# A change to a kernel

A Trainium2 kernel in raw Bass for eight cores. Each change is traced through the code before it is run; then its result is given, and at the end why.

## The inputs

From the reference program:

~~~python
kernel_name = 'mk_sandwich_d1_jaxref_2048_ee11a4'
def setup_inputs(seed: int = 0):
    np.random.seed(seed)
    _w = jnp.asarray
    def _L0_attn_setup():
        import jax, jax.numpy as jnp
        import numpy as np
        B, T, C = (4, 4096, 2048)
        def _scan_op(a, bb):
            g_i, v_i = a
            g_j, v_j = bb
            return (g_j * g_i, g_j * v_i + v_j)
        key = jax.random.key(seed)
        k1, k2 = jax.random.split(key)
        x = jax.random.normal(k1, (B, T, C), dtype=jnp.float32)
        W = jax.random.normal(k2, (2 * C, C), dtype=jnp.float32) * (1.0 / np.sqrt(C))
        b = jnp.zeros((2 * C,), dtype=jnp.float32)
        return {'x': x, 'W': W, 'b': b}
    _L0_attn_in = _L0_attn_setup()
    def _L0_ffn_setup():
        import jax, jax.numpy as jnp
        import numpy as np
        B, S, D, H = (8, 4096, 2048, 5120)
        def ternarize_weight(w):
            abs_mean = jnp.maximum(jnp.mean(jnp.abs(w)), 1e-05)
            thr = 0.7 * abs_mean
            one = jnp.ones((), dtype=w.dtype)
            q = jnp.where(w > thr, one, jnp.where(w < -thr, -one, jnp.zeros((), dtype=w.dtype)))
            return w + jax.lax.stop_gradient(q * abs_mean - w)
        key = jax.random.key(seed)
        k1, k2, k3 = jax.random.split(key, 3)
        x = jax.random.normal(k1, (B, S, D), dtype=jnp.float32)
        w_fc = jax.random.normal(k2, (H, D), dtype=jnp.float32) / np.sqrt(D).astype(np.float32)
        w_proj = jax.random.normal(k3, (D, H), dtype=jnp.float32) / np.sqrt(H).astype(np.float32)
        return {'x': x, 'w_fc': w_fc, 'w_proj': w_proj}
    _L0_ffn_in = _L0_ffn_setup()
    _d = {
        "L0_attn_x": _L0_attn_in["x"],
        "L0_attn_W": _L0_attn_in["W"],
        "L0_attn_b": _L0_attn_in["b"],
        "L0_ffn_w_fc": _L0_ffn_in["w_fc"],
        "L0_ffn_w_proj": _L0_ffn_in["w_proj"],
    }
    _x0 = _d["L0_attn_x"]
    _d["L0_attn_x"] = jax.random.normal(jax.random.fold_in(jax.random.key(seed), 1), (16, 2048, 2048), dtype=_x0.dtype)
    del _x0
    return _d
~~~

## The kernel

This version passes the check below.

~~~python
import contextlib
import numpy as np
import concourse.bass as bass
import concourse.mybir as mybir
from concourse.bass_utils import run_bass_kernel_spmd
F32 = mybir.dt.float32
BF16 = mybir.dt.bfloat16
FP8 = mybir.dt.float8e4
AF = mybir.ActivationFunctionType
ALU = mybir.AluOpType
AX = mybir.AxisListType
T, C, D, H = 4096, 2048, 4096, 5120
SEQ = 2048
EPS = 1e-5
P = 128
KC = C // P
NP = C // P
CHA = 256
NA = T // CHA
TA = CHA // P
CHF = 512
NF = T // CHF
TF = CHF // P
HT = H // P
NCB = C // 512
HG = 2
NW = 5
NST = 4
NPC = 5
HH = HT // 2
NS = 14
NZ = 7
QDT = FP8
class Line:
    def __init__(self, sem):
        self.sem, self.n, self.todo, self.seen = sem, 0, [], {}
    def wait(self, *marks):
        for m in marks:
            if m is None:
                continue
            if isinstance(m, list):
                self.wait(*m)
                continue
            sem, v = m
            if self.seen.get(sem.name, 0) >= v:
                continue
            self.seen[sem.name] = v
            self.todo.append(lambda e, sem=sem, v=v: e.wait_ge(sem, v))
    def do(self, f, *marks):
        self.wait(*marks)
        self.n += 1
        sem = self.sem
        self.todo.append(lambda e: f(e).then_inc(sem, 1))
        return (sem, self.n)
    def quiet(self, f, *marks):
        self.wait(*marks)
        self.todo.append(f)
    def dma(self, slot, f, *marks):
        self.wait(*marks)
        slot.n += 16
        sem, n = slot.sem, slot.n
        self.todo.append(lambda e: f(e).then_inc(sem, 16))
        return (sem, n)
    def play(self, e):
        for f in self.todo:
            f(e)
class Slot:
    def __init__(self, sem):
        self.sem, self.n = sem, 0
class op:
    @staticmethod
    def activation(*a, **k):
        return lambda e: e.activation(*a, **k)
    @staticmethod
    def bn_aggr(*a, **k):
        return lambda e: e.bn_aggr(*a, **k)
    @staticmethod
    def bn_stats(*a, **k):
        return lambda e: e.bn_stats(*a, **k)
    @staticmethod
    def copy(*a, **k):
        return lambda e: e.copy(*a, **k)
    @staticmethod
    def dma_start(*a, **k):
        return lambda e: e.dma_start(*a, **k)
    @staticmethod
    def matmul(*a, **k):
        return lambda e: e.matmul(*a, **k)
    @staticmethod
    def memset(*a, **k):
        return lambda e: e.memset(*a, **k)
    @staticmethod
    def scalar_tensor_tensor(*a, **k):
        return lambda e: e.scalar_tensor_tensor(*a, **k)
    @staticmethod
    def tensor_copy(*a, **k):
        return lambda e: e.tensor_copy(*a, **k)
    @staticmethod
    def tensor_reduce(*a, **k):
        return lambda e: e.tensor_reduce(*a, **k)
    @staticmethod
    def tensor_scalar(*a, **k):
        return lambda e: e.tensor_scalar(*a, **k)
    @staticmethod
    def tensor_tensor(*a, **k):
        return lambda e: e.tensor_tensor(*a, **k)
    @staticmethod
    def tensor_tensor_scan(*a, **k):
        return lambda e: e.tensor_tensor_scan(*a, **k)
    @staticmethod
    def transpose(*a, **k):
        return lambda e: e.transpose(*a, **k)
def build_program():
    nc = bass.Bass("TRN2", target_bir_lowering=False)
    x_d = nc.dram_tensor("x", [T // P, P, C], F32, kind="ExternalInput").ap()
    w_d = nc.dram_tensor("W", [NP, 2, 2, P, 8 * P], F32, kind="ExternalInput").ap()
    bT_d = nc.dram_tensor("bT", [P, D // P], F32, kind="ExternalInput").ap()
    wfc_d = nc.dram_tensor("wfc", [HT, 2, P, 8 * P], F32, kind="ExternalInput").ap()
    wpj_d = nc.dram_tensor("wpj", [2, HH, 2, P, 2 * 512], F32, kind="ExternalInput").ap()
    id32_d = nc.dram_tensor("id32", [P, P], F32, kind="ExternalInput").ap()
    out_d = nc.dram_tensor("out", [T // P, P, C], F32, kind="ExternalOutput").ap()
    x1_d = nc.dram_tensor("x1_s", [T // P, P, C], F32).ap()
    qfc_d = nc.dram_tensor("qfc_s", [HT, P, KC * P], QDT).ap()
    xh_d = nc.dram_tensor("xh_s", [T // P, P, C], BF16).ap()
    w7_d = nc.dram_tensor("w7_s", [7, P, 2, HH, 512], QDT).ap()
    h_d = nc.dram_tensor("h_s", [T // P, P, HT * P], BF16).ap()
    est = contextlib.ExitStack()
    sem = lambda n: est.enter_context(nc.semaphore(n))
    slots = lambda n, k: [Slot(sem(f"{n}{i}")) for i in range(k)]
    with est:
        PE, DVE, ACT, POOL, SP = (Line(sem("s_" + n)) for n in ("pe", "dve", "act", "pool", "sp"))
        def sb(stack, n, s, d):
            return stack.enter_context(nc.sbuf_tensor(n, s, d))
        bT = sb(est, "bT_sb", [P, D // P], F32)
        id32 = sb(est, "id32_sb", [P, P], F32)
        mhalf = sb(est, "mhalf", [P, 1], F32)
        def columns(name, names, w):
            t = sb(est, name, [P, w * len(names)], F32)
            return {n: t[:, w * i:w * i + w] for i, n in enumerate(names)}
        amc = columns("amc", ("am_fc", "thr_fc", "nthr_fc", "am_pj", "thr_pj", "nthr_pj", "amsq_pj", "red"), 1)
        acc = sb(est, "acc", [P, 80], F32)
        st1 = sb(est, "st1", [P, 24], F32)
        st2 = sb(est, "st2", [P, 24], F32)
        st4 = [st1, st2]
        sm = columns("sm", ("mv1", "mv2", "mv3", "mv4"), 2)
        s1 = columns("s1", ("ve1", "rs1", "nm1", "ve2", "rs2", "ve3", "rs3", "nm3", "ve4", "rs4", "sc4", "bs4"), 1)
        nm2 = sb(est, "nm2", [P, T // P], F32)
        cm = contextlib.ExitStack()
        xin = sb(cm, "xin", [P, C], F32)
        xn = sb(cm, "xn", [P, C], BF16)
        slab = [sb(cm, f"slab{i}", [P, 1024], F32) for i in range(3)]
        xr = sb(cm, "xr", [P, C], F32)
        qst = [sb(cm, f"qst{i}", [P, 1024], QDT) for i in range(3)]
        xn3 = sb(cm, "xn3", [P, C], BF16)
        cm.close()
        cp = contextlib.ExitStack()
        xb = [sb(cp, f"xb{i}", [P, C // 2], F32) for i in range(2)]
        y = [sb(cp, f"y{i}", [P, C], F32) for i in range(2)]
        hs1 = sb(cp, "hs1", [P, HH, P], BF16)
        pc_b = [sb(cp, f"pc{i}", [P, HH, P], BF16) for i in range(3, NPC)]
        cp.close()
        cw = contextlib.ExitStack()
        sb(cw, "gap0", [P, 12 * 1024], FP8)
        xr2 = sb(cw, "xr2", [P, C], F32)
        sb(cw, "gap1", [P, 12 * 1024], FP8)
        NX = 4
        hTx = sb(cw, "hTx", [P, NX, CHA], F32)
        cw.close()
        cf = contextlib.ExitStack()
        wx1 = sb(cf, "wx1", [P, 4, 3, 1024], QDT)
        sb(cf, "gap2", [P, 12 * 1024], FP8)
        hst_b = [sb(cf, f"hst_b{i}", [P, TF, HG, P], BF16) for i in range(NST)]
        wx2 = sb(cf, "wx2", [P, 1, 3, 1024], QDT)
        cf.close()
        sb(est, "below", [P, 39 * 1024], FP8)
        psA = [est.enter_context(nc.psum_tensor(f"psA{i}", [P, 512], F32)) for i in range(4)]
        psB = est.enter_context(nc.psum_tensor("psB", [P, 2048], F32))
        bankA = [t[:, :] for t in psA]
        bankB = [psB[:, i * 512:(i + 1) * 512] for i in range(4)]
        ra = contextlib.ExitStack()
        wt = sb(ra, "wt", [P, NP, 2, KC * P], BF16)
        xnT = [sb(ra, f"xnT{i}", [P, KC, CHA], BF16) for i in range(2)]
        gt = [sb(ra, f"gt{i}", [P, CHA], F32) for i in range(2)]
        NHT = 21
        hTr = sb(ra, "hTr", [P, NHT, CHA], F32)
        ra.close()
        rf = contextlib.ExitStack()
        xn1T0 = sb(rf, "xn1T0", [P, KC, CHF], BF16)
        zb = [sb(rf, f"zb{i}", [P, CHF], F32) for i in range(NZ)]
        wq = sb(rf, "wq", [P, HT, KC * P], QDT)
        xn1T1 = sb(rf, "xn1T1", [P, KC, CHF], BF16)
        q4 = [sb(rf, f"q4_{i}", [P, 4, 512], QDT) for i in range(2)]
        q5 = [sb(rf, f"q5_{i}", [P, 5, 512], QDT) for i in range(2)]
        tx = sb(rf, "tx", [P, KC // 2, CHF // 2], BF16)
        wx0 = sb(rf, "wx0", [P, 9, 3, 1024], QDT)
        rf.close()
        xn1T = [xn1T0, xn1T1]
        wx = [t[:, g] for t, n in ((wx0, 9), (wx1, 4), (wx2, 1)) for g in range(n)]
        rh = contextlib.ExitStack()
        sb(rh, "gap3", [P, 126 * 1024], FP8)
        hst_a = [sb(rh, f"hst_a{i}", [P, TF, HG, P], BF16) for i in range(NST)]
        rh.close()
        rp = contextlib.ExitStack()
        pc = [sb(rp, f"pc{i}", [P, HH, P], BF16) for i in range(3)] + pc_b
        hs0 = sb(rp, "hs0", [P, HH, P], BF16)
        w7 = {}
        w7_half = lambda m, c: w7.__setitem__((m, c), sb(rp, f"w7_{m}{c}", [P, HH, 512], QDT))
        w7_half(6, 1)
        for m in (3, 4, 1, 2):
            w7_half(m, 0)
            w7_half(m, 1)
        w7_half(6, 0)
        sb(rp, "gap4", [P, 6 * 1024], FP8)
        for m in (5, 7):
            w7_half(m, 0)
            w7_half(m, 1)
        rp.close()
        hsum = [hs0, hs1]
        d_c = slots("d_c", 1)[0]
        d_xh = slots("d_xh", 1)[0]
        d_w = slots("d_slab", NW)
        d_xin = slots("d_xin", 1)[0]
        d_tr = slots("d_tr", 2)
        d_xr = slots("d_xr", 2)
        d_xb = slots("d_xb", 2)
        d_st = slots("d_st", 2)
        d_q7 = slots("d_q7", 2)
        d_q = slots("d_q", 3)
        d_wq = slots("d_wq", 10)
        d_wp = slots("d_wp", 7)
        d_hs = slots("d_hs", NST)
        d_pc = slots("d_pc", NPC)
        SP.dma(d_c, op.dma_start(out=bT[:, :], in_=bT_d[:, :]))
        t_const = SP.dma(d_c, op.dma_start(out=id32[:, :], in_=id32_d[:, :]))
        t_half = DVE.do(op.memset(mhalf[:, :], -0.5))
        ring = {"at": 0, "of": 4}
        bank_free = {("A", i): None for i in range(4)} | {("B", i): None for i in range(4)}
        wt_read = {}
        x1_mark = {}
        def next_bank():
            n = ring["at"] % ring["of"]
            ring["at"] += 1
            return ("AB"[n // 4], n % 4), (bankA + bankB)[n]
        xnT_mark = {k: [] for k in range(NA)}
        xnT_free = [None, None]
        xn1T_mark = {q: [] for q in range(NF)}
        xn1T_free = [None, None]
        free = {"xin": None, "xn": None, "nm1": None, "rs1": None, "rs2": None,
                "xn3": None, "nm3": None, "mv1": None, "mv3": None, "xr": None, "rs4": None, "sc4": None, "bs4": None}
        def scaling(n, st, src, t_in):
            mv, ve, rs, nm = sm[f"mv{n}"], s1[f"ve{n}"], s1[f"rs{n}"], s1[f"nm{n}"]
            for j in range(4):
                t = DVE.do(op.bn_stats(st[:, 6 * j:6 * j + 6], src[:, 512 * j:512 * j + 512]), t_in)
            t = DVE.do(op.bn_aggr(mv, st[:, :]), t, free[f"mv{n}"])
            DVE.do(op.tensor_scalar(out=ve, in0=mv[:, 1:2], scalar1=EPS, scalar2=None, op0=ALU.add), t)
            t = DVE.do(op.tensor_scalar(out=mv[:, 0:1], in0=mv[:, 0:1], scalar1=-1.0, scalar2=None, op0=ALU.mult), t)
            t = POOL.do(op.tensor_tensor(out=rs, in0=ve, in1=mhalf[:, :], op=ALU.pow), t, t_half, free[f"nm{n}"])
            t = POOL.do(op.tensor_tensor(out=nm, in0=mv[:, 0:1], in1=rs, op=ALU.mult), t)
            free[f"mv{n}"] = t
            return t
        def ln_stats(src, t_in):
            return scaling(1, st1, src, t_in)
        def ln_norm(src, t, out=None):
            free["nm1"] = t = ACT.do(op.activation(
                out=(xn if out is None else out)[:, :], in_=src[:, :], func=AF.Identity,
                bias=s1["nm1"], scale=s1["rs1"]), t, free["xn"] if out is None else None)
            return t
        def ln_transpose(n, t):
            k, tt = divmod(n, TA)
            t = SP.dma(d_tr[k % 2], op.dma_start(out=xnT[k % 2][:, :, tt * P:(tt + 1) * P], in_=xn[:, :],
                                                 transpose=True), t, xnT_free[k % 2])
            free["xn"] = t
            xnT_mark[k].append(t)
        def ln_load(n):
            return SP.dma(d_xin, op.dma_start(out=xin[:, :], in_=x_d[n]), free["xin"])
        def rows():
            t_in = ln_load(TA)
            yield
            for n in range(TA, T // P):
                t = ln_stats(xin, t_in)
                yield
                t = ln_norm(xin, t)
                free["xin"] = t
                yield
                if n + 1 < T // P:
                    t_in = ln_load(n + 1)
                yield
                ln_transpose(n, t)
                yield
        xh_mark = {}
        def x3_load(q, tiles=range(TF)):
            for tt in tiles:
                n = q * TF + tt
                xn1T_mark[q].append(SP.dma(d_tr[q % 2], op.dma_start(
                    out=xn1T[q % 2][:, :, tt * P:(tt + 1) * P], in_=xh_d[n], transpose=True),
                    xh_mark[n], xn1T_free[q % 2]))
        qfc_mark = {}
        stage = [s[:, :] for s in slab] + [xr[:, 0:1024], xr[:, 1024:2048]]
        slab_free = [None] * NW
        q_free = [None] * 3
        nslab = [0]
        def slab_load(src, n=3):
            i = nslab[0] % n
            nslab[0] += 1
            t = SP.dma(d_w[i], op.dma_start(out=stage[i], in_=src), slab_free[i])
            return i, t
        acc_free, acc_end = [None], [None]
        phase = [""]
        half = [False]
        def abs_pass(srcs):
            phase[0] = "abs"
            ahead = []
            for n in range(len(srcs)):
                while len(ahead) < min(3, len(srcs) - n):
                    ahead.append(slab_load(srcs[n + len(ahead)]))
                i, t = ahead.pop(0)
                acc_end[0] = slab_free[i] = ACT.do(op.activation(out=stage[i], in_=stage[i], func=AF.Abs,
                                                    accum_out=acc[:, n:n + 1]), t, acc_free[0])
                yield
        def tern_pass(srcs, thr, dst, marks):
            phase[0] = "tern"
            ahead = []
            def lower(n, i, t):
                return ACT.do(op.activation(out=qst[n % 3][:, :], in_=stage[i], func=AF.Sign, scale=1.0 - 2.0 ** -24,
                                            bias=thr, saturate=False), t, q_free[n % 3])
            def store(n, t):
                q_free[n % 3] = marks[n] = SP.dma(d_q[n % 3], op.dma_start(out=dst(n), in_=qst[n % 3][:, :]), t)
            done = None
            for n in range(len(srcs)):
                while len(ahead) < min(3, len(srcs) - n):
                    ahead.append(slab_load(srcs[n + len(ahead)]))
                i, t = ahead.pop(0)
                k = n % 3
                t = lower(n, i, t)
                if done is not None:
                    store(n - 1, done)
                half[0] = True
                yield
                half[0] = False
                slab_free[i] = done = DVE.do(op.scalar_tensor_tensor(
                    out=qst[k][:, :], in0=stage[i], scalar=thr, in1=qst[k][:, :],
                    op0=ALU.is_gt, op1=ALU.min, saturate=False), t)
                yield
            store(len(srcs) - 1, done)
        def mean_abs(n, am, thr, nthr):
            t = DVE.do(op.tensor_reduce(out=amc["red"][:, :], in_=acc[:, 0:n], axis=AX.X, op=ALU.add),
                       acc_end[0])
            acc_free[0] = t
            ones = stage[0][:, 0:P]
            t = DVE.do(op.memset(ones, 1.0), slab_free[0])
            yield
            yield
            yield
            key, bank = next_bank()
            slab_free[0] = t = PE.do(op.matmul(bank[:, 0:1], ones, amc["red"][:, :], start=True, stop=True),
                                     t, bank_free[key])
            yield
            t = DVE.do(op.tensor_scalar(out=amc[am][:, :], in0=bank[:, 0:1], scalar1=1.0 / (H * C),
                                        scalar2=EPS, op0=ALU.mult, op1=ALU.max), t)
            bank_free[key] = t
            t = DVE.do(op.tensor_scalar(out=amc[thr][:, :], in0=amc[am][:, :], scalar1=0.7,
                                        scalar2=None, op0=ALU.mult), t)
            t = DVE.do(op.tensor_scalar(out=amc[nthr][:, :], in0=amc[thr][:, :], scalar1=-1.0,
                                        scalar2=None, op0=ALU.mult), t)
            DVE.wait(t)
            ACT.wait(t)
        def prep_fc():
            fcs = [wfc_d[ht, k] for ht in range(HT) for k in range(2)]
            yield from abs_pass(fcs)
            yield from mean_abs(80, "am_fc", "thr_fc", "nthr_fc")
            yield from tern_pass(fcs, amc["thr_fc"][:, :],
                                 lambda n: qfc_d[n // 2][:, (n % 2) * 1024:(n % 2 + 1) * 1024], qfc_mark)
        q7_free = [[], []]
        q7_done = []
        def prep_pj(start):
            pjs = [wpj_d[c, g, s] for c in range(2) for g in range(HH) for s in range(2)]
            yield from abs_pass(pjs)
            yield from mean_abs(80, "am_pj", "thr_pj", "nthr_pj")
            t = DVE.do(op.tensor_scalar(out=amc["amsq_pj"][:, :], in0=amc["am_pj"][:, :],
                                        scalar1=amc["am_pj"][:, :], scalar2=None, op0=ALU.mult))
            DVE.wait(t, start)
            ACT.wait(start)
            phase[0] = "tern"
            ahead = []
            def q4_half(n):
                return q4[(n // 2) % 2][:, 2 * (n % 2):2 * (n % 2) + 2, :].rearrange("p a n -> p (a n)")
            def lower(n, i, t):
                return ACT.do(op.activation(out=q4_half(n), in_=stage[i], func=AF.Sign, scale=1.0 - 2.0 ** -24,
                                            bias=amc["thr_pj"][:, :], saturate=False), t, *q7_free[(n // 2) % 2])
            def store(u, t):
                k, c, g = u % 2, u // HH, u % HH
                SP.dma(d_q7[k], op.dma_start(out=w7_d[0:2, :, c, g, :].rearrange("a p n -> p a n"),
                                             in_=q4[k][:, 0::3, :]), t)
                q7_free[k] = [SP.dma(d_q7[k], op.dma_start(
                    out=w7_d[2:7, :, c, g, :].rearrange("a p n -> p a n"), in_=q5[k][:, :, :]), t)]
            done = low = None
            for n in range(len(pjs)):
                if done is not None:
                    store(n // 2 - 1, done)
                    done = None
                while len(ahead) < min(3, len(pjs) - n):
                    ahead.append(slab_load(pjs[n + len(ahead)]))
                i, t = ahead.pop(0)
                k, h = (n // 2) % 2, n % 2
                dst = q4_half(n)
                if low is None:
                    low = lower(n, i, t)
                t = DVE.do(op.scalar_tensor_tensor(
                    out=dst, in0=stage[i], scalar=amc["thr_pj"][:, :], in1=dst,
                    op0=ALU.is_gt, op1=ALU.min, saturate=False), low)
                slab_free[i] = t
                half[0] = True
                yield
                half[0] = False
                if h == 1:
                    DVE.do(op.tensor_tensor(out=q5[k][:, 0:2, :], in0=q4[k][:, 0::2, :], in1=q4[k][:, 1::2, :],
                                            op=ALU.add, saturate=False), t, *q7_free[k])
                    DVE.do(op.tensor_tensor(out=q5[k][:, 2:4, :], in0=q4[k][:, 0:2, :], in1=q4[k][:, 2:4, :],
                                            op=ALU.subtract, saturate=False))
                    done = DVE.do(op.tensor_tensor(out=q5[k][:, 4, :], in0=q4[k][:, 0, :], in1=q4[k][:, 3, :],
                                                   op=ALU.add, saturate=False))
                if ahead:
                    low = lower(n + 1, *ahead[0])
                yield
            store(2 * HH - 1, done)
            q7_done.extend(q7_free[0] + q7_free[1])
        w_mark = {}
        w_todo = [(j, r, k) for j in range(NP) for r in range(2) for k in range(2)]
        w_ahead = []
        def w_prefetch(n, depth):
            while len(w_ahead) < min(depth, len(w_todo) - n):
                a = w_todo[n + len(w_ahead)]
                w_ahead.append(slab_load(w_d[a[0], a[1], a[2]], NW))
        def w_load():
            for n, (j, r, k) in enumerate(w_todo):
                w_prefetch(n, NW)
                i, t = w_ahead.pop(0)
                dst = wt[:, j, r, k * 1024:(k + 1) * 1024]
                if r == 0:
                    t = DVE.do(op.tensor_copy(out=dst, in_=stage[i]), t)
                else:
                    t = ACT.do(op.copy(out=dst, in_=stage[i]), t)
                slab_free[i] = t
                w_mark[j, r, k] = t
                if k == 1:
                    yield
        hT_mark = {}
        hT_free = [None] * (NHT + NX)
        gt_free = [None, None]
        gt_at, ngt = {}, [0]
        def hid(k, j):
            n = k * NP + j
            return NHT + n if n < NX else (n - NX) % NHT
        def hT(k, j, a, b):
            i = hid(k, j)
            return hTr[:, i, a:b] if i < NHT else hTx[:, i - NHT, a:b]
        def gemm1(k, j):
            key, bank = next_bank()
            PE.wait(bank_free[key], *xnT_mark[k])
            for role in range(2):
                if k == 0:
                    PE.wait(w_mark[j, role, 0], w_mark[j, role, 1])
                for ct in range(KC):
                    f = op.matmul(
                        bank[:, role * CHA:(role + 1) * CHA], wt[:, j, role, ct * P:(ct + 1) * P],
                        xnT[k % 2][:, ct, :], start=(ct == 0), stop=(ct == KC - 1))
                    if role == 1 and ct == KC - 1:
                        t = PE.do(f)
                    else:
                        PE.quiet(f)
            wt_read[j] = t
            if j == NP - 1:
                xnT_free[k % 2] = t
            return key, bank, t
        def scan(k, j, key, bank, t):
            n, i = ngt[0] % 2, hid(k, j)
            ngt[0] += 1
            if k % (SEQ // CHA) == 0:
                init, t0 = 0.0, None
            else:
                init, t0 = hT(k - 1, j, CHA - 1, CHA), hT_mark[k - 1, j]
            ACT.do(op.activation(out=gt[n][:, :], in_=bank[:, 0:CHA], func=AF.Sigmoid,
                                 bias=bT[:, j:j + 1]), t, t_const, gt_free[n])
            t = ACT.do(op.activation(out=hT(k, j, 0, CHA), in_=bank[:, CHA:2 * CHA], func=AF.Tanh,
                                     bias=bT[:, NP + j:NP + j + 1]), hT_free[i])
            bank_free[key] = t
            t = DVE.do(op.tensor_tensor_scan(
                out=hT(k, j, 0, CHA), data0=gt[n][:, :], data1=hT(k, j, 0, CHA), initial=init,
                op0=ALU.mult, op1=ALU.add), t, t0)
            gt_free[n] = t
            hT_mark[k, j] = t
        t_trans = {}
        def trans(k, tt, pairs):
            for j in pairs:
                i = hid(k, j)
                PE.wait(hT_mark[k, j], *(bank_free["B", b] for b in range(4)), t_const)
                t = PE.do(op.transpose(
                    psB[:, j * P:(j + 1) * P], hT(k, j, tt * P, (tt + 1) * P), id32[:, :]))
                t_trans[k, tt] = t
                if tt == TA - 1:
                    hT_free[i] = t
        class Back:
            def __init__(self, k):
                self.k, self.t, self.buf, self.t_x = k, {}, {}, {}
            def x(self, tt):
                row = self.k * TA + tt
                other = self.k == 0 and tt == 1
                self.buf[tt] = xr2 if other else xr
                before = slab_free[0:2] if other else [free["xr"], slab_free[3], slab_free[4]]
                self.t_x[tt] = POOL.dma(d_xr[other], op.dma_start(out=self.buf[tt][:, :], in_=x_d[row]), *before)
            def s(self, tt):
                for j in range(4):
                    tb = DVE.do(op.bn_stats(st2[:, 6 * j:6 * j + 6], psB[:, 512 * j:512 * j + 512]),
                                t_trans[self.k, tt])
                t = DVE.do(op.bn_aggr(sm["mv2"][:, :], st2[:, :]), tb)
                t = DVE.do(op.tensor_scalar(out=s1["ve2"][:, :], in0=sm["mv2"][:, 1:2], scalar1=EPS,
                                            scalar2=None, op0=ALU.add), t)
                self.t[tt] = POOL.do(op.tensor_tensor(out=s1["rs2"][:, :], in0=s1["ve2"][:, :], in1=mhalf[:, :],
                                                      op=ALU.pow), t, t_half, free["rs2"])
            def t_(self, tt):
                buf = self.buf[tt]
                row = self.k * TA + tt
                self.tn = DVE.do(op.scalar_tensor_tensor(
                    out=nm2[:, row:row + 1], in0=sm["mv2"][:, 0:1], scalar=-1.0, in1=s1["rs2"][:, :],
                    op0=ALU.mult, op1=ALU.mult), self.t[tt])
                t = DVE.do(op.scalar_tensor_tensor(
                    out=buf[:, :], in0=psB[:, :], scalar=s1["rs2"][:, :], in1=buf[:, :],
                    op0=ALU.mult, op1=ALU.add), self.t_x[tt])
                for b in range(4):
                    bank_free["B", b] = t
                free["rs2"] = self.t[tt] = t
                x1_mark[row] = POOL.dma(d_st[buf is xr2], op.dma_start(out=x1_d[row], in_=buf[:, :]), t)
            def s3(self, tt):
                self.t[tt] = scaling(3, st2, self.buf[tt], self.t[tt])
            def n3(self, tt):
                row, buf = self.k * TA + tt, self.buf[tt]
                t = ACT.do(op.activation(out=xn3[:, :], in_=buf[:, :], func=AF.Identity,
                                         bias=s1["nm3"][:, :], scale=s1["rs3"][:, :]),
                           self.t[tt], free["xn3"])
                free["nm3"] = t
                free["xn3"] = xh_mark[row] = POOL.dma(d_xh, op.dma_start(out=xh_d[row], in_=xn3[:, :]), t)
                if buf is xr2:
                    slab_free[0] = slab_free[1] = [x1_mark[row], t]
                else:
                    free["xr"] = [x1_mark[row], t]
        wq_mark = {}
        hst_free = [[] for _ in range(NST)]
        h_mark = {q: [] for q in range(NF)}
        nhst, nz = [0], [0]
        z_free = [None] * NZ
        fc_read, wx_mark = {}, {}
        st_end = [None]
        def wq_load(g):
            wq_mark[g] = SP.dma(
                d_wq[g], op.dma_start(out=wq[:, 4 * g:4 * g + 4, :], in_=qfc_d[4 * g:4 * g + 4].rearrange("a p c -> p a c")),
                wt_read[4 + g], *(qfc_mark[8 * g + m] for m in range(8)))
        def z_next():
            i = nz[0] % NZ
            nz[0] += 1
            return i
        def hst_next():
            i = nhst[0] % NST
            nhst[0] += 1
            return i
        def hst_of(q, i):
            return (hst_b if q else hst_a)[i]
        def h_store(q, i, ht, t):
            m = POOL.dma(d_hs[i], op.dma_start(
                out=h_d[q * TF:(q + 1) * TF, :, ht * P:(ht + HG) * P].rearrange("a p c -> p a c"),
                in_=hst_of(q, i)[:, :, :, :].rearrange("p a s b -> p a (s b)")), t)
            hst_free[i] = [m]
            h_mark[q].append(m)
        at = {}
        def fc(q, ht):
            key, bank = next_bank()
            PE.wait(bank_free[key], wq_mark[ht // 4], *xn1T_mark[q])
            for ct in range(KC):
                f = op.matmul(bank, wq[:, ht, ct * P:(ct + 1) * P], xn1T[q % 2][:, ct, :],
                              start=(ct == 0), stop=(ct == KC - 1))
                if ct == KC - 1:
                    t = PE.do(f)
                else:
                    PE.quiet(f)
            fc_read[ht] = t
            z = z_next()
            t = ACT.do(op.activation(out=zb[z][:, :], in_=bank, func=AF.Relu, scale=amc["am_fc"][:, :]),
                       t, z_free[z])
            bank_free[key] = t
            if ht % HG == 0:
                at["hst"] = hst_next()
            i = at["hst"]
            t = ACT.do(op.activation(out=hst_of(q, i)[:, :, ht % HG, :],
                                     in_=zb[z][:, :].rearrange("p (a b) -> p a b", a=TF),
                                     func=AF.Square), t, *hst_free[i])
            z_free[z] = t
            if ht % HG == HG - 1:
                h_store(q, i, ht - 1, t)
        K2, T2 = KC // 2, CHF // 2
        def wq_of(g, r, c):
            return wq[:, g + HH * (r - 1), (c - 1) * K2 * P:c * K2 * P]
        def wx_make(g, *marks):
            DVE.wait(wq_mark[g // 4], wq_mark[(g + HH) // 4], *marks)
            for n, (a, b) in enumerate((((1, 1), (2, 2)), ((1, 1), (1, 2)), ((2, 1), (2, 2)))):
                t = DVE.do(op.tensor_tensor(out=wx[g][:, n, :], in0=wq_of(g, *a), in1=wq_of(g, *b), op=ALU.add,
                                            saturate=False))
            wx_mark[g] = t
        def wx_place(g):
            DVE.do(op.tensor_tensor(out=wq_of(g, 1, 2), in0=wq_of(g, 1, 2), in1=wq_of(g, 2, 2), op=ALU.subtract,
                                    saturate=False), wx_mark[g], fc_read[g + HH])
            wx_mark[g] = DVE.do(op.tensor_tensor(out=wq_of(g, 2, 1), in0=wq_of(g, 1, 1), in1=wq_of(g, 2, 1),
                                                 op=ALU.subtract, saturate=False))
        def w_operand(g, m, ct):
            c = slice(ct * P, (ct + 1) * P)
            if m in (1, 5, 2):
                return wx[g][:, {1: 0, 5: 1, 2: 2}[m], c]
            return wq_of(g, *{3: (1, 1), 4: (2, 2), 7: (1, 2), 6: (2, 1)}[m])[:, c]
        def b_of(x, r, c):
            return x[:, (r - 1) * K2:r * K2, (c - 1) * T2:c * T2]
        t_mark = {}
        def t_make(q):
            x, o = xn1T[q % 2], xn1T[(q + 1) % 2]
            at["t"] = {3: b_of(o, 1, 1), 1: b_of(o, 1, 2), 7: b_of(o, 2, 1), 4: b_of(o, 2, 2), 6: tx[:, :, :],
                       5: b_of(x, 2, 2), 2: b_of(x, 1, 1)}
            DVE.wait(fc_read[HT - 1], st_end[0], *xn1T_mark[q])
            for m, a, b, o in ((3, (1, 2), (2, 2), ALU.subtract), (1, (1, 1), (2, 2), ALU.add),
                               (7, (2, 1), (2, 2), ALU.add), (4, (2, 1), (1, 1), ALU.subtract),
                               (6, (1, 1), (1, 2), ALU.add)):
                t_mark[q, m] = DVE.do(op.tensor_tensor(out=at["t"][m], in0=b_of(x, *a), in1=b_of(x, *b), op=o))
        def seven(q, g):
            zi, zm = {}, {}
            hs = {1: hst_next(), 2: hst_next()}
            h_part = {1: 0, 2: 0}
            def put(r, c, bank, t):
                zi[r, c] = z = z_next()
                zm[r, c] = ACT.do(op.copy(out=zb[z][:, :], in_=bank), t, z_free[z])
                return zm[r, c]
            def add(r, c, bank, t, how="add"):
                z = zb[zi[r, c]][:, :]
                a, b, o = {"add": (z, bank, ALU.add), "sub": (z, bank, ALU.subtract), "rsub": (bank, z, ALU.subtract)}[how]
                zm[r, c] = DVE.do(op.tensor_tensor(out=z, in0=a, in1=b, op=o), t, zm[r, c])
                return zm[r, c]
            def finish(r, c):
                z, i = zi[r, c], hs[r]
                t = ACT.do(op.activation(out=zb[z][:, :], in_=zb[z][:, :], func=AF.Relu, scale=amc["am_fc"][:, :]),
                           zm[r, c])
                t = ACT.do(op.activation(
                    out=hst_of(q, i)[:, 2 * c - 2:2 * c, :, :].rearrange("p a s b -> p s a b"),
                    in_=zb[z][:, :].rearrange("p (s a b) -> p s a b", s=2, a=2), func=AF.Square), t, *hst_free[i])
                z_free[z] = t
                h_part[r] += 1
                if h_part[r] == 2:
                    h_store(q, i, g + HH * (r - 1), t)
            for m in (5, 2, 3, 1, 7, 4, 6):
                key, bank = next_bank()
                PE.wait(bank_free[key], t_mark.get((q, m)), wx_mark[g], wx_mark[g + 1])
                for s in range(2):
                    for ct in range(K2):
                        f = op.matmul(bank[:, s * T2:(s + 1) * T2], w_operand(g + s, m, ct), at["t"][m][:, ct, :],
                                      start=(ct == 0), stop=(ct == K2 - 1))
                        if s == 1 and ct == K2 - 1:
                            t = PE.do(f)
                        else:
                            PE.quiet(f)
                if m == 5:
                    put(1, 2, bank, t)
                    bank_free[key] = put(1, 1, bank, t)
                if m == 2:
                    put(2, 1, bank, t)
                    bank_free[key] = put(2, 2, bank, t)
                if m == 3:
                    add(1, 2, bank, t)
                    bank_free[key] = add(2, 2, bank, t, "rsub")
                    finish(1, 2)
                if m == 1:
                    add(1, 1, bank, t, "rsub")
                    bank_free[key] = add(2, 2, bank, t)
                if m == 7:
                    bank_free[key] = add(1, 1, bank, t)
                if m == 4:
                    add(1, 1, bank, t)
                    bank_free[key] = add(2, 1, bank, t)
                    finish(1, 1)
                    finish(2, 1)
                if m == 6:
                    bank_free[key] = add(2, 2, bank, t, "sub")
                    finish(2, 2)
                yield
            st_end[0] = t
        NPR = T // P // 2
        w7_mark = {}
        W7_AT = {2: 0, 5: 1, 6: 2, 7: 3, 4: 4, 3: 5, 1: 6}
        pc_free = []
        a_at, a_mark = {}, {}
        s_free, s_mark, nsum = [[], []], {}, [0]
        y_free = [[], []]
        xb_free, xb_mark, nxb = [None, None], {}, [0]
        st4_free = [None, None]
        def w7_load(m, *marks):
            for c in range(2):
                w7_mark[m] = SP.dma(d_wp[m - 1], op.dma_start(out=w7[m, c][:, :, :], in_=w7_d[W7_AT[m]][:, c]),
                                    *marks, *q7_done)
        def a_load(p, r, c):
            i, marks = pc_free.pop(0)
            t = 2 * p + r - 1
            a_at[p, r, c] = i
            a_mark[p, r, c] = SP.dma(d_pc[i], op.dma_start(
                out=pc[i][:, :, :], in_=h_d[t][:, (c - 1) * HH * P:c * HH * P].rearrange("p (a b) -> p a b", a=HH)),
                *marks, *h_mark[t // TF])
        def a_of(p, rc):
            return pc[a_at[p, rc // 10, rc % 10]]
        def a_sum(p, m, a, b, o):
            i = nsum[0] % 2
            nsum[0] += 1
            t = DVE.do(op.tensor_tensor(out=hsum[i][:, :, :], in0=a_of(p, a)[:, :, :], in1=a_of(p, b)[:, :, :], op=o),
                       a_mark[p, a // 10, a % 10], a_mark[p, b // 10, b % 10], *s_free[i])
            s_mark[p, m] = (i, t)
            return t
        def product(p, m, use):
            raw = {3: 11, 4: 22}.get(m)
            if raw:
                lhs = a_of(p, raw)
                PE.wait(a_mark[p, raw // 10, raw % 10])
            else:
                i, t = s_mark[p, m]
                lhs = hsum[i]
                PE.wait(t)
            PE.wait(w7_mark[m])
            for c in range(2):
                key, bank = next_bank()
                PE.wait(bank_free[key])
                for ht in range(HH):
                    f = op.matmul(bank, lhs[:, ht, :], w7[m, c][:, ht, :], start=(ht == 0), stop=(ht == HH - 1))
                    if ht == HH - 1:
                        t = PE.do(f)
                    else:
                        PE.quiet(f)
                bank_free[key] = use(c, bank, t)
            if not raw:
                s_free[i] = [t]
            return t
        y_mark = {}
        def y_at(r, h, c):
            return y[r - 1][:, ((h - 1) * 2 + c) * 512:((h - 1) * 2 + c + 1) * 512]
        def y_set(r, h, c, bank, t):
            y_mark[r, h, c] = ACT.do(op.copy(out=y_at(r, h, c), in_=bank), t, *y_free[r - 1])
            return y_mark[r, h, c]
        def y_add(r, h, c, bank, t, how="add", last=False):
            a, b, o = {"add": (bank, y_at(r, h, c), ALU.add), "sub": (y_at(r, h, c), bank, ALU.subtract),
                       "rsub": (bank, y_at(r, h, c), ALU.subtract)}[how]
            m = DVE.do(op.tensor_tensor(out=y_at(r, h, c), in0=a, in1=b, op=o), t, y_mark[r, h, c])
            y_mark[r, h, c] = m
            if last:
                n = (h - 1) * 2 + c
                y_mark[r, h, c] = DVE.do(op.bn_stats(st4[r - 1][:, 6 * n:6 * n + 6], y_at(r, h, c)), m, st4_free[r - 1])
            return m
        def use3(c, bank, t):
            y_set(1, 2, c, bank, t)
            return y_set(2, 2, c, bank, t)
        def use1(c, bank, t):
            m = y_set(1, 1, c, bank, t)
            DVE.wait(m)
            return y_add(2, 2, c, bank, t)
        def use5(c, bank, t):
            y_add(1, 2, c, bank, t, last=True)
            return y_add(1, 1, c, bank, t, "sub")
        def use7(c, bank, t):
            return y_add(1, 1, c, bank, t)
        def use4(c, bank, t):
            m = y_set(2, 1, c, bank, t)
            DVE.wait(m)
            return y_add(1, 1, c, bank, t, "sub", last=True)
        def use2(c, bank, t):
            y_add(2, 1, c, bank, t, "rsub", last=True)
            return y_add(2, 2, c, bank, t, "sub")
        def use6(c, bank, t):
            return y_add(2, 2, c, bank, t, last=True)
        def xb_load(t):
            for i in range(2):
                k = nxb[0] % 2
                nxb[0] += 1
                xb_mark[t, i] = SP.dma(d_xb[k], op.dma_start(out=xb[k][:, :], in_=x1_d[t][:, i * 1024:(i + 1) * 1024]),
                                       xb_free[k], x1_mark[t])
        def ln4(t, r, pieces):
            m = DVE.do(op.bn_aggr(sm["mv4"][:, :], st4[r - 1][:, :]), *(y_mark[r, h, c] for h in (1, 2) for c in (0, 1)),
                       free["bs4"])
            st4_free[r - 1] = m
            m = DVE.do(op.tensor_scalar(out=s1["ve4"][:, :], in0=sm["mv4"][:, 1:2],
                                        scalar1=amc["amsq_pj"][:, :], scalar2=EPS,
                                        op0=ALU.mult, op1=ALU.add), m)
            m = POOL.do(op.tensor_tensor(out=s1["rs4"][:, :], in0=s1["ve4"][:, :], in1=mhalf[:, :],
                                         op=ALU.pow), m, t_half, free["rs4"])
            m = DVE.do(op.tensor_scalar(out=s1["sc4"][:, :], in0=s1["rs4"][:, :],
                                        scalar1=amc["am_pj"][:, :], scalar2=None, op0=ALU.mult), m, free["sc4"])
            free["rs4"] = m
            mb = DVE.do(op.scalar_tensor_tensor(
                out=s1["bs4"][:, :], in0=sm["mv4"][:, 0:1], scalar=-1.0, in1=s1["sc4"][:, :],
                op0=ALU.mult, op1=ALU.mult), m, free["bs4"])
            mb = DVE.do(op.tensor_tensor(out=s1["bs4"][:, :], in0=s1["bs4"][:, :], in1=nm2[:, t:t + 1], op=ALU.add), mb)
            w = 1024 // pieces
            for i in range(2):
                x = xb[i]
                for j in range(pieces):
                    c = slice(j * w, (j + 1) * w)
                    cy = slice(i * 1024 + j * w, i * 1024 + (j + 1) * w)
                    m = ACT.do(op.activation(out=x[:, c], in_=x[:, c], func=AF.Identity,
                                             bias=s1["bs4"][:, :]), mb, xb_mark[t, i])
                    free["bs4"] = m
                    m = DVE.do(op.scalar_tensor_tensor(
                        out=x[:, c], in0=y[r - 1][:, cy], scalar=s1["sc4"][:, :], in1=x[:, c],
                        op0=ALU.mult, op1=ALU.add), m)
                    free["sc4"] = m
                    xb_free[i] = POOL.dma(d_st[i], op.dma_start(out=out_d[t][:, cy], in_=x[:, c]), m)
            y_free[r - 1] = [m]
        def pair(p):
            nxt = p + 1 < NPR
            m3 = product(p, 3, use3)
            if nxt:
                a_load(p + 1, 1, 1)
            a_sum(p, 5, 11, 12, ALU.add)
            product(p, 1, use1)
            xb_load(2 * p)
            t = a_sum(p, 7, 12, 22, ALU.subtract)
            pc_free.append((a_at[p, 1, 2], [t]))
            product(p, 5, use5)
            if nxt:
                a_load(p + 1, 2, 2)
            t2 = a_sum(p, 2, 21, 22, ALU.add)
            product(p, 7, use7)
            t = a_sum(p, 6, 21, 11, ALU.subtract)
            pc_free.append((a_at[p, 1, 1], [t, m3]))
            pc_free.append((a_at[p, 2, 1], [t]))
            m4 = product(p, 4, use4)
            pc_free.append((a_at[p, 2, 2], [m4, t2]))
            ln4(2 * p, 1, 1)
            if nxt:
                a_load(p + 1, 1, 2)
                a_load(p + 1, 2, 1)
            product(p, 2, use2)
            xb_load(2 * p + 1)
            if nxt:
                a_sum(p + 1, 1, 11, 22, ALU.add)
            product(p, 6, use6)
            ln4(2 * p + 1, 2, 1 if nxt else 2)
        def step(g, n=1):
            for _ in range(n):
                if g is None or next(g, "end") == "end":
                    return
        def drain(g):
            for _ in g:
                pass
        PREP = prep_fc()
        owed = [0.0]
        def prep_steps(g, rate):
            owed[0] += rate
            while owed[0] >= 1.0:
                owed[0] -= 1.0
                step(g)
        t_a = SP.dma(d_xin, op.dma_start(out=xin[:, :], in_=x_d[0]))
        t_b = SP.dma(d_xb[0], op.dma_start(out=xr[:, :], in_=x_d[1]))
        w_prefetch(0, 3)
        wl = w_load()
        free["xin"] = t_a = ln_norm(xin, ln_stats(xin, t_a))
        ln_transpose(0, t_a)
        slab_free[3] = slab_free[4] = t_b = ln_norm(xr, ln_stats(xr, t_b))
        step(wl, 1)
        ln_transpose(1, t_b)
        step(wl, 1)
        ROWS = rows()
        step(ROWS)
        BACK = {3: "s0", 4: "t0", 5: "q0", 7: "s1 n0", 8: "x1", 11: "t1", 12: "q1", 14: "n1"}
        def back_do(back, parts):
            for p in parts.split():
                part = {"x": back.x, "s": back.s, "t": back.t_, "q": back.s3, "n": back.n3}[p[0]]
                part(int(p[1]))
        def back_slot(back, j):
            if j < 3:
                trans(back.k, 0, [12 + j])
            back_do(back, BACK.get(j, ""))
        def back_late(back, j):
            if j == 2:
                trans(back.k, 0, [15])
            if j == 5:
                trans(back.k, 1, range(NP))
        AHEAD = 9
        for j in range(NP):
            step(ROWS, {0: 2, 1: 2, 2: 2, 3: 2, 12: 1, 13: 1, 14: 1}.get(j, 0))
            step(wl, 2)
            if j >= 13:
                trans(0, 0, range(11) if j == 13 else [j - 3])
            scan(0, j, *gemm1(0, j))
            if j >= NP - AHEAD:
                scan(1, j - (NP - AHEAD), *gemm1(1, j - (NP - AHEAD)))
        back = Back(0)
        late = []
        for j in range(AHEAD, NP):
            n = j - AHEAD
            step(ROWS, {0: 2, 2: 2, 3: 1}.get(n, 0))
            if n == 0:
                trans(0, 0, [13, 14, 15])
            back_do(back, {0: "x0 x1", 1: "s0", 2: "t0", 3: "q0", 4: "s1 n0", 5: "t1", 6: "q1"}.get(n, ""))
            late.append((j, gemm1(1, j)))
            if n == 2:
                trans(0, 1, range(NP))
                free["xn3"] = t_trans[0, 1]
            if n >= 2:
                for m, g in late:
                    scan(1, m, *g)
                late = []
        q_free = [t_trans[0, 1]] * 3
        for k in range(2, NA):
            last = k == NA - 1
            for j in range(NP):
                if k == 2 and j == 0:
                    first, back = back, Back(1)
                    back_do(first, "n1")
                    back_do(back, "x0")
                    trans(1, 0, range(12))
                back_slot(back, j)
                if j >= 13:
                    trans(k, 0, {13: range(9), 14: (9, 10), 15: (11,)}[j])
                if last:
                    if j == 4:
                        xn1T_free[0] = wt_read[1]
                        x3_load(0)
                elif j in (0, 2, 3, 4, 8, 10, 11, 12):
                    step(ROWS)
                twice = phase[0] == "tern" and j in (6, 9)
                if phase[0] != "tern":
                    step(PREP, (k, j) > (2, 0))
                elif j in (1, 2, 6, 9, 10, 13, 14, 15):
                    step(PREP)
                if last and j in (11, 13):
                    wq_load((j - 11) // 2)
                g = gemm1(k, j)
                back_late(back, j)
                scan(k, j, *g)
                if half[0]:
                    step(PREP)
                if twice:
                    step(PREP, 2)
            back = Back(k)
            back_do(back, "x0")
        drain(PREP)
        xn1T_free[1] = wt_read[NP - 1]
        PREP2 = prep_pj(wt_read[NP - 1])
        def prep_two(rate):
            prep_steps(PREP2, rate)
            if half[0]:
                step(PREP2)
        for ht in range(HT):
            if ht < NP:
                back_slot(back, ht)
                if ht == NP - 1:
                    a_end = (PE.sem, PE.n), (DVE.sem, DVE.n), (ACT.sem, ACT.n), *q_free
            if ht in (15, 21, 27, 33):
                x3_load(1, [(ht - 15) // 6])
            if ht % 4 == 1 and ht < 32:
                wq_load(2 + ht // 4)
            if 17 <= ht < 17 + NS:
                wx_make(ht - 17, *a_end)
            if ht >= 30:
                wx_place(ht - 30)
            prep_two(0.9)
            fc(0, ht)
            back_late(back, ht)
        q7_free[0] = q7_free[1] = [m for f in hst_free for m in f]
        hst_free = [[free["xr"]] + f for f in hst_free]
        ring["of"], ring["at"] = 8, 0
        plain = list(range(NS, HH)) + list(range(HH + NS, HT))
        FIRST = 2
        for q in range(1, NF):
            last = q == NF - 1
            if last:
                drain(PREP2)
            t_make(q)
            if q == 1:
                for g in range(HT - 30, NS):
                    wx_place(g)
            for ht in plain[:FIRST]:
                fc(q, ht)
            for g in range(0, NS, 2):
                for n, _ in enumerate(seven(q, g)):
                    if not last and n < 6:
                        prep_two(0.34 if phase[0] == "abs" else 0.28)
            xn1T_free[(q + 1) % 2] = st_end[0]
            if last:
                pc_free += [(i, [st_end[0]]) for i in range(3)]
                for r, c in ((1, 1), (2, 2), (1, 2)):
                    a_load(0, r, c)
                    if r == c == 1:
                        w7_load(3, st_end[0])
                for m in (1, 5, 7):
                    w7_load(m, st_end[0], *a_end)
            for n, ht in enumerate(plain[FIRST:]):
                if not last:
                    if n == 0:
                        x3_load(q + 1)
                    if n < 8:
                        prep_two(1.6 if phase[0] == "abs" else 0.97)
                elif n == 6:
                    w7_load(4, fc_read[HH - 1])
                fc(q, ht)
        m_end = fc_read[HT - 1]
        z_end = (ACT.sem, ACT.n)
        h_end = [m for f in hst_free for m in f]
        w7_load(2, m_end)
        w7_load(6, m_end, z_end)
        pc_free += [(3, [*h_end, st_end[0]]), (4, [*h_end, st_end[0]])]
        a_load(0, 2, 1)
        s_free = [[z_end], h_end]
        xb_free = [st_end[0], st_end[0]]
        y_free = [[st_end[0], *slab_free[:3]], [st_end[0], *slab_free[:3]]]
        a_sum(0, 1, 11, 22, ALU.add)
        for p in range(NPR):
            pair(p)
        for s in d_st:
            SP.wait((s.sem, s.n))
            POOL.wait((s.sem, s.n))
        with nc.Block() as block:
            @block.sync
            def _(e):
                SP.play(e)
            @block.tensor
            def _(e):
                PE.play(e)
            @block.vector
            def _(e):
                DVE.play(e)
            @block.scalar
            def _(e):
                ACT.play(e)
            @block.gpsimd
            def _(e):
                POOL.play(e)
    return nc
def kernel(L0_attn_x, L0_attn_W, L0_attn_b, L0_ffn_w_fc, L0_ffn_w_proj):
    f = lambda a: np.asarray(a, dtype=np.float32)
    x, W, b, wfc, wpj = map(f, (L0_attn_x, L0_attn_W, L0_attn_b, L0_ffn_w_fc, L0_ffn_w_proj))
    c = np.ascontiguousarray
    Wl = c(W.reshape(2, NP, P, 2, 8, P).transpose(1, 0, 3, 5, 4, 2)).reshape(NP, 2, 2, P, 8 * P)
    wfcl = c(wfc.reshape(HT, P, 2, 8, P).transpose(0, 2, 4, 3, 1)).reshape(HT, 2, P, 8 * P)
    wpjl = c(wpj.reshape(2, 2, 512, 2, HH, P).transpose(1, 4, 3, 5, 0, 2)).reshape(2, HH, 2, P, 1024)
    bT = c(b.reshape(D // P, P).T)
    id32 = np.eye(P, dtype=np.float32)
    nc = build_program()
    in_maps = []
    for i in range(8):
        xs = c(x[2 * i:2 * i + 2]).reshape(T // P, P, C)
        in_maps.append(dict(x=xs, W=Wl, bT=bT, wfc=wfcl, wpj=wpjl, id32=id32))
    res = run_bass_kernel_spmd(nc, in_maps, core_ids=list(range(8)))
    outs = [np.asarray(r["out"]).reshape(2, SEQ, C) for r in res.results]
    return np.concatenate(outs, axis=0)
~~~

## The check

Each version is built for the chip and then run in the instruction-level simulator with its race detector on. The run must end, and the outputs must be finite and agree with the reference within bounds. A version can fail by a data race, a semaphore race, a deadlock, NaN or inf, wrong values, a read of memory that it has not written, or a refusal by the build. The simulator fills memory that was never written with NaN and refuses most reads of bytes that still belong to an earlier tile.

## Change 1, to the kernel above

~~~diff
--- before.py
+++ after.py
@@ -184,6 +184,10 @@
         NHT = 21
         hTr = sb(ra, "hTr", [P, NHT, CHA], F32)
         ra.close()
+        rs = contextlib.ExitStack()
+        sb(rs, "gap5", [P, 146 * 1024], FP8)
+        xs = sb(rs, "xs", [P, C], F32)
+        rs.close()
         rf = contextlib.ExitStack()
         xn1T0 = sb(rf, "xn1T0", [P, KC, CHF], BF16)
         zb = [sb(rf, f"zb{i}", [P, CHF], F32) for i in range(NZ)]
@@ -265,12 +269,15 @@
                 out=(xn if out is None else out)[:, :], in_=src[:, :], func=AF.Identity,
                 bias=s1["nm1"], scale=s1["rs1"]), t, free["xn"] if out is None else None)
             return t
-        def ln_transpose(n, t):
+        def ln_transpose(n, t, src=None):
             k, tt = divmod(n, TA)
-            t = SP.dma(d_tr[k % 2], op.dma_start(out=xnT[k % 2][:, :, tt * P:(tt + 1) * P], in_=xn[:, :],
-                                                 transpose=True), t, xnT_free[k % 2])
-            free["xn"] = t
+            t = SP.dma(d_tr[k % 2], op.dma_start(out=xnT[k % 2][:, :, tt * P:(tt + 1) * P],
+                                                 in_=(xn if src is None else src)[:, :], transpose=True),
+                       t, xnT_free[k % 2])
+            if src is None:
+                free["xn"] = t
             xnT_mark[k].append(t)
+            return t
         def ln_load(n):
             return SP.dma(d_xin, op.dma_start(out=xin[:, :], in_=x_d[n]), free["xin"])
         def rows():
@@ -856,15 +863,18 @@
                 owed[0] -= 1.0
                 step(g)
         t_a = SP.dma(d_xin, op.dma_start(out=xin[:, :], in_=x_d[0]))
-        t_b = SP.dma(d_xb[0], op.dma_start(out=xr[:, :], in_=x_d[1]))
-        w_prefetch(0, 3)
+        t_b = SP.dma(d_xb[0], op.dma_start(out=xs[:, :], in_=x_d[1]))
+        w_prefetch(0, NW)
         wl = w_load()
-        free["xin"] = t_a = ln_norm(xin, ln_stats(xin, t_a))
+        t_a = ln_stats(xin, t_a)
+        step(wl, 2)
+        free["xin"] = t_a = ln_norm(xin, t_a)
+        t_b = ln_stats(xs, t_b)
         ln_transpose(0, t_a)
-        slab_free[3] = slab_free[4] = t_b = ln_norm(xr, ln_stats(xr, t_b))
+        t_b = ln_norm(xs, t_b, xn3)
+        hT_free[0:8] = [t_b] * 8
         step(wl, 1)
-        ln_transpose(1, t_b)
-        step(wl, 1)
+        hT_free[NHT + 3] = ln_transpose(1, t_b, xn3)
         ROWS = rows()
         step(ROWS)
         BACK = {3: "s0", 4: "t0", 5: "q0", 7: "s1 n0", 8: "x1", 11: "t1", 12: "q1", 14: "n1"}
~~~

### Trace

1. The hunks in order.
- Hunk 1: a new overlay stack `rs` with `gap5` (146 KiB) and `xs` [P, 2048] F32 (8 KiB).
- Hunk 2: `ln_transpose` takes `src`, skips `free["xn"]` when `src` is given, and returns its mark. It touches `d_tr`, `xnT`, `xnT_mark`.
- Hunk 3: row 1 loads into `xs` on `d_xb[0]`; `w_prefetch(0, NW)` fills five slabs; `step(wl, 2)` moves between `ln_stats` and `ln_norm` of row 0; `ln_stats(xs)` is split from its norm; row 1 is normed into `xn3`; `hT_free[0:8]` and `hT_free[NHT + 3]` get marks; the `slab_free[3]`/`[4]` assignment is removed; `wl` steps total 3 instead of 2.

2. Where does `xs` land? `rs` opens at the base of `ra`. `wt` is 16·2·2048·2 B = 128 KiB; two `xnT` are 16·256·2 B = 8 KiB each, ending at 144; two `gt` are 1 KiB each, ending at 146. `hTr` runs from 146 to 167 KiB at 1 KiB a slot. So `xs` covers 146 to 154, which is `hTr` slots 0 to 7, inside space already used by `ra`.

3. Is `xs` written before it is read, and released before `hTr` is written? The SP DMA writes it and gives `d_xb[0]` = 16. `bn_stats` waits on that mark. The ACT norm waits on the POOL `nm1` mark, which follows from those `bn_stats` through the `bn_aggr`, `tensor_scalar`, pow chain. With n = k·16 + j, `hid` gives slot 0 at n = 4, that is (0, 4), up to slot 7 at (0, 11); (1, 0) is n = 16, slot 12. The Tanh in `scan` waits `hT_free[i]`, now the ACT norm mark of row 1. That norm is the last reader of `xs`, so the eight first writes are ordered after it.

4. Where does `xn3` lie against `hTx`? In `cm`: `xin` 0–8 KiB, `xn` 8–12, slabs 12–24, `xr` 24–32, `qst` 32–35, `xn3` 35–39. In `cw`: `gap0` 0–12, `xr2` 12–20, `gap1` 20–32, `hTx` 32–36. Slot 3 of `hTx` (35–36) overlaps `xn3`. It is `hid(0, 3)` = `NHT + 3` = 24, and the list has 25 entries. `hT_free[NHT + 3] = ln_transpose(1, t_b, xn3)` makes the Tanh of (0, 3) wait for the transposing DMA that reads `xn3`. The next writer of `xn3` is `n3`, behind `free["xn3"] = t_trans[0, 1]`, a PE mark after `gemm1(0, ·)`, which waits on `xnT_mark[0]`. The order holds there too.

5. `d_tr[0]`: the two transposes give 16 and 32. Before the change the second was held behind the first through `free["xn"]`; now both can be in flight. `gemm1` calls `PE.wait(bank_free[key], *xnT_mark[k])`, which emits a wait for 16 and then one for 32. Can the wait for 16 be met by a mixture? The Trainium skill page "DMA: Bandwidth & Descriptors" states that two DMAs in flight on one semaphore can fill an intermediate count early. The data is safe since 32 follows before any matmul, but the wait for 16 is now ambiguous. `free["xn"]` also stays at (`d_tr0`, 16): ACT waits on it in `ln_norm` for row 2 before overwriting `xn`. SP issues transpose 1 after the ACT norm mark alone, with no wait on `d_tr0` ≥ 16. This is a semaphore race candidate, met at the first `gemm1`. `x3_load` has a similar pattern for PE in the passing code, so the detector's view of it is uncertain.

6. Five-deep prefetch. Slots 3 and 4 are the halves of `xr`, which row 1 no longer uses, so `slab_free[3]`/`[4]` at None is correct. `step(wl, 2)` handles n = 0..3: each `w_prefetch(n, NW)` tops up to five, and the load into slot 0 at n = 1 waits on the DVE copy of n = 0. On SP the order is x0, x1, slabs 0–4, slabs 5–7, transpose 0. No mark there depends on a later SP item, so no cycle forms. Copies for r = 0 go to DVE (n = 0, 1), r = 1 to ACT (n = 2, 3). One `step` ends at each k == 1, so two steps cover four slabs.

7. The statistics buffers are shared: `st1`, `mv1`, `ve1`, `rs1`, `nm1`. DVE counts: memset 1; row 0 `bn_stats` 2–5, `bn_aggr` 6, `ve` 7, negate 8; copies 9, 10; row 1 `bn_stats` 11–14. POOL: `rs` 1, `nm` 2.
- `rs1`/`nm1` for row 1: `ln_norm(xin, t_a)` is called before `ln_stats(xs, t_b)`, so `free["nm1"]` already holds the ACT mark, and the pow waits on it.
- `mv1`: `bn_aggr` waits `free["mv1"]` = POOL 2.
- `ve1`: written after that `bn_aggr` completes, so after the POOL read.
- `st1`: the first row 1 `bn_stats` writes `st1[:, 0:6]`, read by `bn_aggr` (DVE 6). It waits only on `d_xb[0]`, but DVE already waited on its own count ≥ 6 before instruction 7, so the write is ordered after the read.

8. The norm of row 1 writes `xn3` with no `free["xn"]` wait; it is the first access to those bytes, as `hTx` slot 3 is first written later. F32 in, BF16 out on ACT is the form used in `n3`. The transpose source is BF16 [P, C], the same shape as `xn`, and both transposes come from SP, one stream.

9. Count of `wl` steps: 32 yields in all. Three before the loop, two per j: after j, 2j + 5 yields, and `gemm1(0, j)` needs 2j + 2. The generator ends earlier, and `step` stops at "end". `xr` is next loaded in `Back.x` behind `slab_free[3]` and `[4]`, which `w_load` sets.

10. Back to row 2. `rows` loads `xin` behind `free["xin"]` (ACT norm of row 0). At j = 0, `step(ROWS, 2)` runs stats and norm; the norm waits `d_tr0` ≥ 16 and writes `xn`. ACT has not waited for 32 before that: the wait at `hT_free[24]` comes at j = 3. In the old code only transpose 0 or, after `free["xn"]` moved, the full 32 was waited on. Now this wait asks for 16 alone. Row 2's load sits behind transpose 1 on SP, so transpose 1 is always issued before ACT reaches the wait.

11. Weighing. The overlays in steps 3 and 4 close, as do the statistics and slabs. The open fault is the wait for 16 on `d_tr[0]` with two unordered DMAs incrementing it, on PE in the first `gemm1`. The forecast is a semaphore race; a report as a data race on `xn` is the second possibility, and a pass follows only if the detector treats same-queue DMAs as completing in order.

Verdict before the run: it fails with a semaphore race (chance of passing: 42 in 100).

### Result

The version failed with a semaphore race.

~~~text
SemaphoreRace: PE (I-1542) waits for semaphore $113 d_tr0 >= 16, which can be met by SP (I-62) (incremented it to 16) and also by SP (I-67) (incremented it to 32): on hardware the wait may pass after either.
~~~

## Trying a fix

Step 5 found this fault. PE (I-1542) is the wait for `d_tr0` >= 16 from `xnT_mark[0]`; SP (I-62) and SP (I-67) are the transposes of rows 0 and 1, likely in that order. Row 1 needs another semaphore, which keeps the overlap.

~~~diff
--- before.py
+++ after.py
@@ -272,5 +272,5 @@
         def ln_transpose(n, t, src=None):
             k, tt = divmod(n, TA)
-            t = SP.dma(d_tr[k % 2], op.dma_start(out=xnT[k % 2][:, :, tt * P:(tt + 1) * P],
+            t = SP.dma(d_tr[k % 2] if src is None else d_xb[0], op.dma_start(out=xnT[k % 2][:, :, tt * P:(tt + 1) * P],
                                                  in_=(xn if src is None else src)[:, :], transpose=True),
                        t, xnT_free[k % 2])
~~~

`d_tr0` now gains only row 0's 16 until row 4, whose transpose follows both waits. Row 1's transpose takes `d_xb[0]` to 32, behind the DVE wait for 16 through the DVE, POOL and ACT chain. PE and ACT wait for 32; the next use is `xb_load`, behind `st_end[0]`. No semaphore is added and no buffer moves. A fault in the early slab or overlay order that the message hid is the remaining risk, and looks small. Chance of passing: 88 in 100.

The patched version passed the check.

The run confirms that row 1's transpose on `d_xb[0]` removes the race and that no other fault follows in this check; the patched version was not run on a chip. It cures the fault: PE and ACT now wait for a count that row 0's transpose alone can fill. Nothing of the change is given up, both transposes included. Making row 1's transpose wait for `free["xn"]` would also mend it, but would lose their overlap.

## Why change 1 failed

Before the change, the norm of row 1 wrote `xn` behind `free["xn"]`, so the second transpose was issued only after the first had landed. Writing `xn3` dropped that wait.

The rule that decides the case comes from the message and from the Trainium skill page "DMA: Bandwidth & Descriptors": the increments of a later DMA in flight can fill an earlier one's count on a shared semaphore.

On a chip, the PE wait for 16 could therefore pass while transpose 0 is still in flight; the wait for 32 follows before any matmul (not run).

The trace in hindsight. Step 5 decided it, and step 10 followed the same count to the write of `xn`. The result settles step 11's doubt: the detector did not take these two DMAs on one queue as completing in order, and it reported the PE wait rather than a data race on `xn`. Step 5's remark that `x3_load` has a similar pattern in the passing code is true; these runs do not show why those waits pass. In the patched version `d_tr0` holds only transpose 0 until the norm of row 2 completes.

To carry over. When a change removes the wait that kept two DMAs on one semaphore in sequence, list every wait on the intermediate count, here 16 of 32. The second DMA can take its own semaphore, or one whose earlier counts have all been waited for, or be issued after the first one's full count or after every wait for it. Where no reader needs the first DMA alone, every wait may ask for the total of both instead.
